# A change to a kernel

A Trainium2 kernel in raw Bass. Each change is traced through the code before it is run; then its result is given, and at the end why.

## The inputs

The reference program's inputs, by name, type and shape:

~~~text
x: float32 [32, 128, 128]
ctx_1024: float32 [32, 128, 128]
g_xattn: float32 [1]
g_ffn: float32 [1]
L0_xattn_W_q: float32 [16, 128, 8]
L0_xattn_W_k: float32 [16, 128, 8]
L0_xattn_W_v: float32 [16, 128, 8]
L0_xattn_W_o: float32 [128, 128]
L0_xattn_b_o: float32 [128]
L0_ffn_W1: float32 [512, 128]
L0_ffn_b1: float32 [512]
L0_ffn_W2: float32 [128, 512]
L0_ffn_b2: float32 [128]
~~~

## The kernel

This version passes the check below.

~~~python
from contextlib import ExitStack
import concourse.bass as bass
from concourse import mybir
P = 128
D = 128
B = 32
H = 16
DK = D // H
FF = 4 * D
FC = FF // P
NPART = 3
PROD = NPART * NPART * DK
MROW = 96
QUAD = 4
UNITS = H // QUAD
PAIRS = H // 2
VW = 2 * DK + 1
BODY = 6
LEAD, LAG = 5, 4
RING = 6
FIRST = LAG + 1
LOOPS = (B - LEAD - 1 - FIRST) // BODY
LAST = FIRST + LOOPS * BODY
GROUP = 4
GROUPS = B // GROUP
CTX = 3
XFIRST, XNEXT = 2, 8
LN_EPS = 1e-5
TWO_ONES = 1 + 0x3F80 / 2 ** 23
ALU = mybir.AluOpType
ACT = mybir.ActivationFunctionType
AX = mybir.AxisListType
F32 = mybir.dt.float32
BF16 = mybir.dt.bfloat16
assert BODY % RING == 0 and BODY % (2 * CTX) == 0 and B % CTX == CTX - 1
def entry(T, m):
    return m if isinstance(T, int) else T * BODY + m
def live(T, m):
    return not isinstance(T, int) or 0 <= m < B
def steps(T, m, per=1, part=None):
    part = per if part is None else part
    if isinstance(T, int):
        return 0 if m < 0 else per * m + part if m < B else per * B
    assert per * m + part > 0
    return T * (BODY * per) + (per * m + part)
def after(eng, sem, T, m, per=1, part=None):
    value = steps(T, m, per, part)
    if not isinstance(value, int) or value > 0:
        eng.wait_ge(sem, value)
def transfers(T, m, ring, per=1):
    if isinstance(T, int):
        return 0 if m < 0 else 16 * per * (m // ring + 1)
    assert m // ring + 1 > 0
    return T * (16 * per * (BODY // ring)) + 16 * per * (m // ring + 1)
def landed(eng, sems, T, m, per=1):
    value = transfers(T, m, len(sems), per)
    if not isinstance(value, int) or value > 0:
        eng.wait_ge(sems[m % len(sems)], value)
def periods(eng, period):
    for n in range(-LEAD - 1, FIRST):
        period(0, n)
    with eng.Fori(0, LOOPS) as T:
        for n in range(FIRST, FIRST + BODY):
            period(T, n)
    for n in range(LAST, B + LAG):
        period(0, n)
def build(nc, x, ctxT, W_attn, W_ffn, gates, biases, out, part_dram):
    with ExitStack() as es:
        def sb(name, shape, dt=F32):
            return es.enter_context(nc.sbuf_tensor(name, shape, dt))
        def ps(name, shape, dt=F32):
            return es.enter_context(nc.psum_tensor(name, shape, dt))
        def sem(name):
            return es.enter_context(nc.semaphore(name))
        xs = sb("xs", [P, B, D])
        ctx_sb = sb("ctx_sb", [D, 2 * CTX, P])
        x2T = sb("x2T", [D, B * P])
        w_attn = sb("w_attn", [D, 4, D])
        wq, wk, wv, wo = (w_attn[:, i] for i in range(4))
        w_ffn = sb("w_ffn", [P, 2 * FF + FC])
        w1, w2, b1_sb = w_ffn[:, 0:FF], w_ffn[:, FF:2 * FF], w_ffn[:, 2 * FF:]
        tern = sb("tern", [P, 2, FF])
        wsum = sb("wsum", [P, 2])
        wscale = sb("wscale", [P, 3, 2])
        gate = sb("gate", [P, 2])
        tgate = sb("tgate", [P, 2])
        brow = sb("brow", [1, 2 * D])
        brest = sb("brest", [1, 2, 2 * D])
        bsplit = sb("bsplit", [1, NPART, 2 * D], BF16)
        bparts = sb("bparts", [NPART, 2 * D], BF16)
        ones3 = sb("ones3", [NPART, P], BF16)
        ones = sb("ones", [P, P])
        ident = sb("ident", [P, P])
        identb = sb("identb", [P, P], BF16)
        mhalf = sb("mhalf", [P, 1])
        st1 = sb("st1", [P, 2, 6])
        mv1 = sb("mv1", [P, 2, 2])
        nv1 = sb("nv1", [P, 2, 2])
        rs1 = sb("rs1", [P, 2])
        xh = sb("xh", [P, 2, D])
        xhT = sb("xhT", [D, 2, P])
        parts = sb("parts", [P, 2, 2, NPART, P], BF16)
        rest = sb("rest", [P, 2, 2, P])
        qa = sb("qa", [P, RING, H, P], BF16)
        ka = sb("ka", [P, RING, H, P], BF16)
        va = sb("va", [P, RING, PAIRS, VW])
        nmax = sb("nmax", [P, 2, H])
        nrest = sb("nrest", [P, 2, 2, H])
        npart = sb("npart", [P, 2, P // H, H], BF16)
        zeros = sb("zeros", [P, 2 * P])
        nT = sb("nT", [NPART * H, 2, P], BF16)
        probs = sb("probs", [P, 2, UNITS, QUAD * P])
        oT = sb("oT", [P, 2, 4 * P])
        rden = sb("rden", [P, 2, H])
        on = sb("on", [P, 2, D])
        onT = sb("onT", [D, 2, P])
        x2 = sb("x2", [P, 2, D])
        st2 = sb("st2", [P, 2, 6])
        mv2 = sb("mv2", [P, 2, 2])
        nv2 = sb("nv2", [P, 2, 2])
        rs2 = sb("rs2", [P, 2])
        xh2 = sb("xh2", [P, 2, D])
        hT = sb("hT", [P, 2, FC, GROUP * P])
        res = sb("res", [P, 2, GROUP, D])
        pS = [ps(f"pS{i}", [P, QUAD * P]) for i in range(2)]
        pT = [ps(f"pT{i}", [P, QUAD * P]) for i in range(2)]
        pO = ps("pO", [P, 4 * P])
        pR = ps("pR", [P, 4 * P])
        pA = ps("pA", [P, 4 * P])
        pB = ps("pB", [P, 4 * P])
        pAb = pA[:, :].bitcast(BF16)
        hbank = [pS[0], pS[1], pT[0], pT[1]]
        ybank = [pO, pR]
        x_in = [sem(f"x_in{i}") for i in range(3)]
        ctx_in = [sem(f"ctx_in{i}") for i in range(2)]
        proj_in, w_in, small_in, bias_in = sem("proj_in"), sem("w_in"), sem("small_in"), sem("bias_in")
        parts_stored = [sem(f"parts_stored{i}") for i in range(3)]
        aug_loaded = [sem(f"aug_loaded{i}") for i in range(RING)]
        max_loaded = [sem(f"max_loaded{i}") for i in range(2)]
        out_stored = [sem(f"out_stored{i}") for i in range(2)]
        ident_zero, ident_made, identb_made, consts_made = (
            sem("ident_zero"), sem("ident_made"), sem("identb_made"), sem("consts_made"))
        q_pad, k_pad = sem("q_pad"), sem("k_pad")
        va_made, pO_made = sem("va_made"), sem("pO_made")
        gates_made, bias_step, bias_split = sem("gates_made"), sem("bias_step"), sem("bias_split")
        wsum_made, wtotal_made, wstep, w_made = sem("wsum_made"), sem("wtotal_made"), sem("wstep"), sem("w_made")
        scored, keyed, pv_done = sem("scored"), sem("keyed"), sem("pv_done")
        o_turned, on_turned, wo_done = sem("o_turned"), sem("on_turned"), sem("wo_done")
        max_turned, xh_turned, projected, xh2_turned = sem("max_turned"), sem("xh_turned"), sem("projected"), sem("xh2_turned")
        reduced, bn1_done, mv1_done, stats1 = sem("reduced"), sem("bn1_done"), sem("mv1_done"), sem("stats1")
        xh_made, rest_made, rden_made, on_made = sem("xh_made"), sem("rest_made"), sem("rden_made"), sem("on_made")
        x2_made, bn2_done, mv2_done, stats2 = sem("x2_made"), sem("bn2_done"), sem("mv2_done"), sem("stats2")
        exped, max_copied, o_copied, on_copied = sem("exped"), sem("max_copied"), sem("o_copied"), sem("on_copied")
        xh_copied, v_copied, first_made, x2_kept, xh2_copied = (
            sem("xh_copied"), sem("v_copied"), sem("first_made"), sem("x2_kept"), sem("xh2_copied"))
        nsplit, max_split, rs1_made, mid_made, parts_made, rs2_made, xh2_made = (
            sem("nsplit"), sem("max_split"), sem("rs1_made"), sem("mid_made"), sem("parts_made"), sem("rs2_made"),
            sem("xh2_made"))
        hidden, gelued, y_done, res_made = sem("hidden"), sem("gelued"), sem("y_done"), sem("res_made")
        x_dram = x.rearrange("b s d -> s b d")
        out_dram = out.rearrange("(g b) s d -> g s b d", b=GROUP)
        block = es.enter_context(nc.Block())
        @block.sync
        def _(sp):
            def load_context(T, m):
                after(sp, projected, T, m - CTX - 1)
                first, group = max(m, 0), (m + 1) // CTX
                slot = (first + 1) % (2 * CTX)
                count = m + CTX - first
                sp.dma_start(ctx_sb[:, slot:slot + count], ctxT[:, bass.ds(entry(T, first), count), :]
                             ).then_inc(ctx_in[group % 2], 16)
            edges = [0, XFIRST, XNEXT, B]
            for i in range(3):
                part = slice(edges[i], edges[i + 1])
                sp.dma_start(xs[:, part, :], x_dram[:, part, :]).then_inc(x_in[i], 16)
                if i < 2:
                    load_context(0, i * CTX - 1)
            def period(T, n):
                m = n + LEAD - 2
                if live(T, m):
                    if isinstance(T, int) and m < RING:
                        sp.wait_ge(q_pad, m + 1)
                        sp.wait_ge(k_pad, m + 1)
                    dslot = m % 3
                    landed(sp, parts_stored, T, m)
                    qsrc = part_dram[dslot, 0].rearrange("i (k h) s -> (i k) (h s)", k=DK)
                    ksrc = part_dram[dslot, 1].rearrange("j (k h) s -> k j (h s)", k=DK)
                    sp.dma_start(qa[0:PROD, m % RING], qsrc.unsqueeze(1).to_broadcast([NPART * DK, NPART, H * P])
                                 ).then_inc(aug_loaded[m % RING], 16)
                    for i in range(NPART):
                        rows = slice(i * NPART * DK, (i + 1) * NPART * DK)
                        sp.dma_start(ka[rows, m % RING], ksrc).then_inc(aug_loaded[m % RING], 16)
                m = n + 1
                if live(T, m):
                    after(sp, max_copied, T, m)
                    sp.dma_start(qa[MROW:MROW + NPART, m % RING], nT[:, m % 2]).then_inc(max_loaded[m % 2], 16)
                m = n + LEAD - 1
                if live(T, m):
                    after(sp, parts_made, T, m)
                    sp.dma_start(part_dram[m % 3].rearrange("w i r s -> r (w i) s"),
                                 parts[:, m % 2].rearrange("p w i s -> p (w i) s")).then_inc(parts_stored[m % 3], 16)
                if live(T, n + LEAD + CTX) and (n + LEAD) % CTX == CTX - 1 and n >= -LEAD:
                    load_context(T, n + LEAD + CTX)
                if isinstance(T, int) and n == -3:
                    sp.wait_ge(bias_split, 1)
                    sp.dma_start(bparts[:, :], bsplit[:, :, :]).then_inc(bias_in, 16)
            periods(sp, period)
            def store(T, g):
                group = g if isinstance(T, int) else T * 2 + g
                sp.wait_ge(res_made, group + 1)
                sp.dma_start(out_dram[group], res[:, g % 2]).then_inc(out_stored[g % 2], 16)
            with sp.Fori(0, GROUPS // 2) as T:
                for g in range(2):
                    store(T, g)
            for g in range(2):
                sp.wait_ge(out_stored[g], 16 * (GROUPS // 2))
        @block.gpsimd
        def _(pool):
            pool.memset(ident[:, :], 0.0).then_inc(ident_zero, 1)
            pool.wait_ge(ident_zero, 1)
            pool.affine_select(out=ident[:, :], in_=ident[:, :], compare_op=ALU.not_equal, fill=1.0, base=0,
                               pattern=[[-1, P]], channel_multiplier=1).then_inc(ident_made, 1)
            pool.memset(zeros[:, :], 0.0).then_inc(consts_made, 1)
            pool.memset(npart[:, :, :, :], 0.0).then_inc(consts_made, 1)
            pool.memset(mhalf[:, :], -0.5).then_inc(consts_made, 1)
            pool.wait_ge(consts_made, 3)
            def period(T, n):
                m = n + LEAD + 1
                if isinstance(T, int) and m < RING:
                    after(pool, rs1_made, T, m - 1)
                    pool.memset(qa[64:P, m].rearrange("p h s -> p (h s)").bitcast(F32), 0.0).then_inc(q_pad, 1)
                    pool.wait_ge(q_pad, m + 1)
                m = n + 1
                if live(T, m):
                    s = m % 2
                    after(pool, reduced, T, m, UNITS)
                    after(pool, max_turned, T, m - 2)
                    pool.tensor_tensor(npart[:, s, 0], nmax[:, s], zeros[:, 0:H], ALU.add).then_inc(nsplit, 1)
                    after(pool, nsplit, T, m, 4, 1)
                    pool.tensor_tensor(nrest[:, s, 0], nmax[:, s], npart[:, s, 0], ALU.subtract).then_inc(nsplit, 1)
                    after(pool, nsplit, T, m, 4, 2)
                    pool.tensor_tensor(npart[:, s, 1], nrest[:, s, 0], zeros[:, 0:H], ALU.add).then_inc(nsplit, 1)
                    after(pool, nsplit, T, m, 4, 3)
                    pool.tensor_tensor(npart[:, s, 2], nrest[:, s, 0], npart[:, s, 1], ALU.subtract
                                       ).then_inc(nsplit, 1)
                m = n + LEAD - 1
                s = m % 2
                if live(T, m):
                    after(pool, rest_made, T, m)
                    landed(pool, parts_stored, T, m - 2)
                    pool.tensor_tensor(parts[:, s, :, 1], rest[:, s], zeros[:, :].rearrange("p (w s) -> p w s", w=2),
                                       ALU.add).then_inc(mid_made, 1)
                k = n - 3
                if live(T, k):
                    after(pool, stats2, T, k)
                    pool.tensor_tensor(rs2[:, k % 2:k % 2 + 1], nv2[:, k % 2, 1:2], mhalf[:, :], ALU.pow
                                       ).then_inc(rs2_made, 1)
                    after(pool, rs2_made, T, k)
                if live(T, m):
                    after(pool, mid_made, T, m)
                    pool.tensor_tensor(parts[:, s, :, 2], rest[:, s], parts[:, s, :, 1], ALU.subtract
                                       ).then_inc(parts_made, 1)
                if live(T, k):
                    pool.tensor_scalar(xh2[:, k % 2], x2[:, k % 2], nv2[:, k % 2, 0:1], rs2[:, k % 2:k % 2 + 1],
                                       ALU.add, ALU.mult).then_inc(xh2_made, 1)
                m = n + LEAD + 1
                if live(T, m):
                    s = m % 2
                    after(pool, stats1, T, m)
                    pool.tensor_tensor(rs1[:, s:s + 1], nv1[:, s, 1:2], mhalf[:, :], ALU.pow).then_inc(rs1_made, 1)
            periods(pool, period)
        @block.scalar
        def _(act):
            act.dma_start(w_attn[:, :, :], W_attn).then_inc(proj_in, 16)
            act.dma_start(gate[:, :], gates.partition_broadcast(P)).then_inc(small_in, 16)
            act.dma_start(brow[:, :], biases).then_inc(small_in, 16)
            act.dma_start(w_ffn[:, :], W_ffn).then_inc(w_in, 16)
            act.wait_ge(small_in, 16 * 2)
            act.activation(tgate[:, :], gate[:, :], ACT.Tanh).then_inc(gates_made, 1)
            act.wait_ge(va_made, 1)
            def exp(T, n, u):
                if not live(T, n):
                    return
                after(act, keyed, T, n, UNITS, u + 1)
                after(act, pv_done, T, n - 2, 2, u // 2 + 1)
                act.activation(probs[:, n % 2, u], pT[u % 2][:, :], ACT.Exp, scale=float(DK) ** -0.5
                               ).then_inc(exped, 1)
            def period(T, n):
                exp(T, n - 1, 2)
                m = n - 2
                if live(T, m):
                    after(act, pv_done, T, m, 2)
                    after(act, o_turned, T, m - 2)
                    act.copy(oT[:, m % 2], pO[:, :]).then_inc(o_copied, 1)
                exp(T, n - 1, 3)
                m = n + 1
                if live(T, m):
                    s = m % 2
                    after(act, max_turned, T, m)
                    landed(act, max_loaded, T, m - 2)
                    act.copy(nT[:, s], pAb[0:NPART * H, 0:P]).then_inc(max_copied, 1)
                exp(T, n, 0)
                m = n - 4
                if live(T, m):
                    after(act, xh2_turned, T, m)
                    e = entry(T, m)
                    act.copy(x2T[:, bass.ds(e * P, P)], pB[:, 0:P]).then_inc(xh2_copied, 1)
                m = n + LEAD
                if live(T, m):
                    after(act, xh_turned, T, m)
                    act.copy(xhT[:, m % 2], pA[:, 0:P]).then_inc(xh_copied, 1)
                m = n - 3
                if live(T, m):
                    after(act, x2_made, T, m)
                    act.copy(xs[:, entry(T, m), :], x2[:, m % 2]).then_inc(x2_kept, 1)
                exp(T, n, 1)
                m = n - 2
                if live(T, m):
                    after(act, on_turned, T, m)
                    act.copy(onT[:, m % 2], pB[:, 0:P]).then_inc(on_copied, 1)
                m = n + LEAD
                if live(T, m):
                    after(act, projected, T, m)
                    stored_before(act, T, m)
                    act.copy(parts[:, m % 2, :, 0], pA[:, 0:2 * P].rearrange("p (w s) -> p w s", w=2)
                             ).then_inc(first_made, 1)
                    after(act, pv_done, T, m - RING, 2)
                    act.copy(va[:, m % RING, :, 0:2 * DK],
                             pA[:, 2 * P:3 * P].rearrange("p (j w) -> p j w", j=PAIRS)).then_inc(v_copied, 1)
            def stored_before(eng, T, m):
                landed(eng, parts_stored, T, m - 2)
            periods(act, period)
            def gelu(T, g):
                group = g if isinstance(T, int) else T * 2 + g
                for c in range(FC):
                    act.wait_ge(hidden, group * FC + (c + 1))
                    if not isinstance(T, int) or g >= 2:
                        act.wait_ge(y_done, group - 1)
                    act.activation(hT[:, g % 2, c], hbank[c][:, :], ACT.Gelu, bias=b1_sb[:, c:c + 1]
                                   ).then_inc(gelued, 1)
            gelu(0, 0)
            gelu(0, 1)
            with act.Fori(1, GROUPS // 2) as T:
                for g in range(2):
                    gelu(T, g)
        @block.vector
        def _(dve):
            dve.memset(ones3[:, :], 1.0).then_inc(identb_made, 1)
            dve.memset(va[:, :, :, :], 1.0).then_inc(va_made, 1)
            dve.wait_ge(ident_made, 1)
            dve.tensor_copy(identb[:, :], ident[:, :]).then_inc(identb_made, 1)
            def split_biases():
                dve.wait_ge(small_in, 16 * 2)
                dve.tensor_copy(bsplit[:, 0], brow[:, :]).then_inc(bias_step, 1)
                dve.wait_ge(bias_step, 1)
                dve.tensor_tensor(brest[:, 0], brow[:, :], bsplit[:, 0], ALU.subtract).then_inc(bias_step, 1)
                dve.wait_ge(bias_step, 2)
                dve.tensor_copy(bsplit[:, 1], brest[:, 0]).then_inc(bias_step, 1)
                dve.wait_ge(bias_step, 3)
                dve.tensor_tensor(bsplit[:, 2], brest[:, 0], bsplit[:, 1], ALU.subtract).then_inc(bias_split, 1)
            def weight_sums():
                dve.wait_ge(w_in, 16)
                dve.memset(ones[:, :], 1.0)
                dve.memset(pO[:, :], 0.0).then_inc(pO_made, 1)
                for i, w in enumerate((w1, w2)):
                    ins = dve.tensor_reduce(wsum[:, i:i + 1], w[:, :], AX.X, ALU.add, apply_absolute_value=True)
                ins.then_inc(wsum_made, 1)
            def ternary():
                dve.wait_ge(wtotal_made, 1)
                dve.tensor_scalar(wscale[:, 0], pR[:, 0:2], 1.0 / (D * FF), 1e-8, ALU.mult, ALU.max).then_inc(wstep, 1)
                dve.wait_ge(wstep, 1)
                dve.tensor_scalar(wscale[:, 1], wscale[:, 0], 0.5, None, ALU.mult).then_inc(wstep, 1)
                dve.tensor_scalar(wscale[:, 2], wscale[:, 0], -0.5, None, ALU.mult).then_inc(wstep, 1)
                dve.wait_ge(wstep, 3)
                for i, w in enumerate((w1, w2)):
                    step = 3 + 3 * i
                    dve.tensor_scalar(tern[:, 0], w[:, :], wscale[:, 1, i:i + 1], None, ALU.is_gt).then_inc(wstep, 1)
                    dve.wait_ge(wstep, step + 1)
                    dve.scalar_tensor_tensor(out=tern[:, 1], in0=w[:, :], scalar=wscale[:, 2, i:i + 1],
                                             in1=tern[:, 0], op0=ALU.is_lt, op1=ALU.subtract).then_inc(wstep, 1)
                    dve.wait_ge(wstep, step + 2)
                    dve.tensor_tensor(tern[:, 0], w[:, :], tern[:, 1], ALU.add).then_inc(wstep, 1)
                    dve.wait_ge(wstep, step + 3)
                    dve.tensor_tensor(w[:, :], w[:, :], tern[:, 0], ALU.subtract).then_inc(w_made, 1)
                    dve.wait_ge(w_made, i + 1)
            def row_max(T, m, u):
                if not live(T, m):
                    return
                after(dve, scored, T, m, UNITS, u + 1)
                if u == 0:
                    after(dve, nsplit, T, m - 2, 4)
                dve.tensor_reduce(nmax[:, m % 2, u * QUAD:(u + 1) * QUAD],
                                  pS[u % 2][:, :].rearrange("p (h s) -> p h s", h=QUAD), AX.X, ALU.max,
                                  negate=True).then_inc(reduced, 1)
            def statistics(T, k, m):
                if live(T, k):
                    dve.bn_aggr(mv2[:, k % 2], st2[:, k % 2]).then_inc(mv2_done, 1)
                if live(T, m):
                    dve.bn_aggr(mv1[:, m % 2], st1[:, m % 2]).then_inc(mv1_done, 1)
                for e, mv, nv, agg, done in ((k, mv2, nv2, mv2_done, stats2), (m, mv1, nv1, mv1_done, stats1)):
                    if live(T, e):
                        after(dve, agg, T, e)
                        dve.tensor_scalar(nv[:, e % 2, 0:1], mv[:, e % 2, 0:1], -1.0, None, ALU.mult)
                        dve.tensor_scalar(nv[:, e % 2, 1:2], mv[:, e % 2, 1:2], LN_EPS, None, ALU.add
                                          ).then_inc(done, 1)
            def period(T, n):
                m = n + LEAD + 1
                if isinstance(T, int) and m < RING:
                    dve.memset(ka[64:P, m].rearrange("p h s -> p (h s)").bitcast(F32), TWO_ONES).then_inc(k_pad, 1)
                row_max(T, n + 2, 0)
                m = n + LEAD - 1
                if live(T, m):
                    s = m % 2
                    after(dve, first_made, T, m)
                    after(dve, v_copied, T, m)
                    after(dve, parts_made, T, m - 2)
                    dve.tensor_tensor(rest[:, s], pA[:, 0:2 * P].rearrange("p (w s) -> p w s", w=2),
                                      parts[:, s, :, 0], ALU.subtract).then_inc(rest_made, 1)
                row_max(T, n + 2, 1)
                m = n + LEAD
                if live(T, m):
                    after(dve, rs1_made, T, m)
                    after(dve, xh_turned, T, m - 2)
                    dve.tensor_scalar(xh[:, m % 2], xs[:, entry(T, m), :], nv1[:, m % 2, 0:1], rs1[:, m % 2:m % 2 + 1],
                                      ALU.add, ALU.mult).then_inc(xh_made, 1)
                m = n - 3
                if live(T, m):
                    s = m % 2
                    if isinstance(T, int) and m == 0:
                        dve.wait_ge(gates_made, 1)
                    after(dve, wo_done, T, m)
                    after(dve, xh2_made, T, m - 2)
                    after(dve, x2_kept, T, m - 2)
                    dve.scalar_tensor_tensor(out=x2[:, s], in0=pB[:, 0:P], scalar=tgate[:, 0:1],
                                             in1=xs[:, entry(T, m), :], op0=ALU.mult, op1=ALU.add).then_inc(x2_made, 1)
                    after(dve, x2_made, T, m)
                    dve.bn_stats(st2[:, s], x2[:, s]).then_inc(bn2_done, 1)
                    after(dve, bn2_done, T, m)
                row_max(T, n + 2, 2)
                m = n - 2
                if live(T, m):
                    s = m % 2
                    after(dve, o_turned, T, m)
                    den = pR[:, :].rearrange("p (b c) -> p b c", b=2)[:, :, 2 * DK:2 * P]
                    den = den.rearrange("p b (r c) -> p b r c", r=2)[:, :, :, 0:97:32]
                    dve.reciprocal(rden[:, s].rearrange("p (b r j) -> p b r j", b=2, r=2), den).then_inc(rden_made, 1)
                    after(dve, rden_made, T, m)
                    dve.tensor_tensor(on[:, s].rearrange("p (h k) -> p h k", h=H),
                                      pR[:, :].rearrange("p (h c) -> p h c", h=H)[:, :, 0:DK],
                                      rden[:, s].unsqueeze(2).to_broadcast([P, H, DK]), ALU.mult
                                      ).then_inc(on_made, 1)
                m = n + LEAD + 1
                if live(T, m):
                    if isinstance(T, int) and m in (0, XFIRST, XNEXT):
                        dve.wait_ge(x_in[(0, XFIRST, XNEXT).index(m)], 16)
                    dve.bn_stats(st1[:, m % 2], xs[:, entry(T, m), :]).then_inc(bn1_done, 1)
                    after(dve, bn1_done, T, m)
                row_max(T, n + 2, 3)
                statistics(T, n - 3, n + LEAD + 1)
                if isinstance(T, int) and n == -4:
                    split_biases()
                    weight_sums()
                if isinstance(T, int) and n == -3:
                    ternary()
            periods(dve, period)
            def residual(T, g):
                group = g if isinstance(T, int) else T * 2 + g
                dve.wait_ge(y_done, group + 1)
                if not isinstance(T, int):
                    dve.wait_ge(out_stored[g], T * 16)
                dve.scalar_tensor_tensor(out=res[:, g], in0=ybank[g][:, :].rearrange("p (b d) -> p b d", b=GROUP),
                                         scalar=tgate[:, 1:2], in1=xs[:, bass.ds(group * GROUP, GROUP), :],
                                         op0=ALU.mult, op1=ALU.add).then_inc(res_made, 1)
            dve.wait_ge(x2_kept, B)
            residual(0, 0)
            residual(0, 1)
            with dve.Fori(1, GROUPS // 2) as T:
                for g in range(2):
                    residual(T, g)
        @block.tensor
        def _(pe):
            pe.wait_ge(ident_made, 1)
            pe.wait_ge(identb_made, 2)
            pe.wait_ge(proj_in, 16)
            def scores(T, n, u):
                if not live(T, n):
                    return
                if u == 0:
                    landed(pe, aug_loaded, T, n, 1 + NPART)
                after(pe, reduced, T, n if u >= 2 else n - 1, UNITS, (u - 2) % UNITS + 1)
                for j in range(QUAD):
                    h = u * QUAD + j
                    mm = pe.matmul(pS[u % 2][:, j * P:(j + 1) * P], qa[0:MROW, n % RING, h], ka[0:MROW, n % RING, h],
                                   start=True, stop=True)
                mm.then_inc(scored, 1)
            def keyed_scores(T, n, u):
                if not live(T, n):
                    return
                if u == 0:
                    landed(pe, max_loaded, T, n)
                after(pe, exped, T, n if u >= 2 else n - 1, UNITS, (u - 2) % UNITS + 1)
                for j in range(QUAD):
                    h = u * QUAD + j
                    mm = pe.matmul(pT[u % 2][:, j * P:(j + 1) * P], ka[:, n % RING, h], qa[:, n % RING, h],
                                   start=True, stop=True)
                mm.then_inc(keyed, 1)
            def probs_v(T, n, b):
                if not live(T, n):
                    return
                after(pe, exped, T, n, UNITS, 2 * b + 2)
                if b == 0:
                    if isinstance(T, int) and n == 0:
                        pe.wait_ge(pO_made, 1)
                    after(pe, v_copied, T, n)
                    after(pe, o_copied, T, n - 1)
                for j in range(4):
                    pr = probs[:, n % 2, 2 * b:2 * b + 2, j * P:(j + 1) * P]
                    mm = pe.matmul(pO[32 * j:32 * j + VW, b * 2 * P:(b + 1) * 2 * P].rearrange("p (r s) -> p r s", r=2),
                                   va[:, n % RING, 4 * b + j], pr, start=True, stop=True)
                mm.then_inc(pv_done, 1)
            def turn_o(T, n):
                if not live(T, n):
                    return
                after(pe, o_copied, T, n)
                after(pe, on_made, T, n - 1)
                for b in range(2):
                    for r in range(2):
                        at = b * 2 * P + r * (P - DK)
                        mm = pe.transpose(pR[:, at:at + P], oT[:, n % 2, (2 * b + r) * P:(2 * b + r + 1) * P], ident[:, :])
                mm.then_inc(o_turned, 1)
            def turn_on(T, n):
                if not live(T, n):
                    return
                after(pe, on_made, T, n)
                after(pe, xh2_copied, T, n - 2)
                pe.transpose(pB[:, 0:P], on[:, n % 2], ident[:, :]).then_inc(on_turned, 1)
            def project_out(T, n):
                if not live(T, n):
                    return
                after(pe, on_copied, T, n)
                if isinstance(T, int) and n == 0:
                    pe.wait_ge(bias_in, 16)
                pe.matmul(pB[:, 0:P], onT[:, n % 2], wo[:, :], start=True, stop=False)
                pe.matmul(pB[:, 0:P], ones3[:, :], bparts[:, 0:D], start=False, stop=True).then_inc(wo_done, 1)
            def turn_xh2(T, n):
                if not live(T, n):
                    return
                after(pe, xh2_made, T, n)
                after(pe, x2_made, T, n + 1)
                after(pe, xh2_copied, T, n - 1)
                pe.transpose(pB[:, 0:P], xh2[:, n % 2], ident[:, :]).then_inc(xh2_turned, 1)
            def turn_max(T, n):
                if not live(T, n):
                    return
                after(pe, nsplit, T, n, 4)
                after(pe, rest_made, T, n + 3)
                after(pe, max_copied, T, n - 1)
                pe.transpose(pAb[:, 0:P], npart[:, n % 2].rearrange("p i h -> p (i h)"), identb[:, :]
                             ).then_inc(max_turned, 1)
            def turn_xh(T, n):
                if not live(T, n):
                    return
                after(pe, xh_made, T, n)
                after(pe, rest_made, T, n - 1)
                after(pe, max_copied, T, n - 4)
                pe.transpose(pA[:, 0:P], xh[:, n % 2], ident[:, :]).then_inc(xh_turned, 1)
            def project(T, n):
                if not live(T, n):
                    return
                after(pe, xh_copied, T, n)
                if n == 0 or n % CTX == CTX - 1:
                    landed_group = (n + 1) // CTX
                    pe.wait_ge(ctx_in[landed_group % 2], T * 16 * (BODY // (2 * CTX)) + 16 * (landed_group // 2 + 1))
                ctx_n = ctx_sb[:, (n + 1) % (2 * CTX)]
                pe.matmul(pA[:, 0:P], wq[:, :], xhT[:, n % 2], start=True, stop=True)
                pe.matmul(pA[:, P:2 * P], wk[:, :], ctx_n, start=True, stop=True)
                pe.matmul(pA[:, 2 * P:3 * P], ctx_n, wv[:, :], start=True, stop=True).then_inc(projected, 1)
            def period(T, n):
                scores(T, n + 2, 0)
                keyed_scores(T, n - 1, 2)
                project_out(T, n - 3)
                scores(T, n + 2, 1)
                keyed_scores(T, n - 1, 3)
                probs_v(T, n - 1, 0)
                turn_o(T, n - 2)
                turn_max(T, n + 1)
                scores(T, n + 2, 2)
                keyed_scores(T, n, 0)
                turn_xh2(T, n - 4)
                turn_xh(T, n + LEAD)
                scores(T, n + 2, 3)
                keyed_scores(T, n, 1)
                turn_on(T, n - 2)
                probs_v(T, n - 1, 1)
                project(T, n + LEAD)
                if isinstance(T, int) and n == -4:
                    pe.wait_ge(wsum_made, 1)
                    pe.matmul(pR[:, 0:2], ones[:, :], wsum[:, :], start=True, stop=True).then_inc(wtotal_made, 1)
            periods(pe, period)
            def up(T, g):
                group = g if isinstance(T, int) else T * 2 + g
                if isinstance(T, int) and g == 0:
                    pe.wait_ge(w_made, 2)
                    pe.wait_ge(reduced, B * UNITS)
                    pe.wait_ge(exped, B * UNITS)
                    pe.wait_ge(xh2_copied, B)
                    pe.wait_ge(on_made, B)
                for c in range(FC):
                    if not isinstance(T, int) or g >= 1:
                        pe.wait_ge(gelued, (group - 1) * FC + (c + 1))
                    pe.matmul(hbank[c][:, :], w1[:, c * P:(c + 1) * P], x2T[:, bass.ds(group * GROUP * P, GROUP * P)],
                              start=True, stop=True).then_inc(hidden, 1)
            def down(T, g):
                group = g if isinstance(T, int) else T * 2 + g
                pe.wait_ge(gelued, (group + 1) * FC)
                if not isinstance(T, int) or g >= 2:
                    pe.wait_ge(res_made, group - 1)
                for b in range(GROUP):
                    to = ybank[g % 2][:, b * D:(b + 1) * D]
                    for c in range(FC):
                        pe.matmul(to, hT[:, g % 2, c, b * P:(b + 1) * P], w2[:, c * D:(c + 1) * D],
                                  start=(c == 0), stop=False)
                    mm = pe.matmul(to, ones3[:, :], bparts[:, D:2 * D], start=False, stop=True)
                mm.then_inc(y_done, 1)
            up(0, 0)
            up(0, 1)
            down(0, 0)
            up(0, 2)
            down(0, 1)
            with pe.Fori(1, GROUPS // 2 - 1) as T:
                up(T, 1)
                down(T, 0)
                up(T, 2)
                down(T, 1)
            up(0, GROUPS - 1)
            down(0, GROUPS - 2)
            down(0, GROUPS - 1)
def kernel(**inputs):
    import numpy as np
    import concourse.bacc as bacc
    from concourse.bass_utils import run_bass_kernel_spmd
    a = {k: np.asarray(v) for k, v in inputs.items()}
    W_attn = [a["L0_xattn_W_" + w].transpose(1, 2, 0).reshape(D, D) for w in "qk"]
    W_attn.append(a["L0_xattn_W_v"].reshape(2, 2, 4, D, DK).transpose(3, 0, 2, 1, 4).reshape(D, D))
    W_attn.append(a["L0_xattn_W_o"].T)
    laid = {
        "x": a["x"],
        "ctxT": a["ctx_1024"].transpose(2, 0, 1),
        "W_attn": np.stack(W_attn, 1),
        "W_ffn": np.concatenate([
            a["L0_ffn_W1"].T,
            a["L0_ffn_W2"].T.reshape(FC, P, D).transpose(1, 0, 2).reshape(P, FF),
            a["L0_ffn_b1"].reshape(FC, P).T], 1),
        "gates": np.concatenate([a["g_xattn"], a["g_ffn"]]),
        "biases": np.concatenate([a["L0_xattn_b_o"], a["L0_ffn_b2"]]).reshape(1, 2 * D),
    }
    nc = bacc.Bacc("TRN2", target_bir_lowering=False, num_devices=1)
    arrays, aps = {}, []
    for name, v in laid.items():
        arrays[name] = np.ascontiguousarray(v)
        aps.append(nc.dram_tensor(name, arrays[name].shape, F32, kind="ExternalInput").ap())
    out = nc.dram_tensor("out", (B, P, D), F32, kind="ExternalOutput").ap()
    part_dram = nc.dram_tensor("part_dram", (3, 2, NPART, P, P), BF16, kind="Internal").ap()
    build(nc, *aps, out, part_dram)
    r = run_bass_kernel_spmd(nc, [arrays], core_ids=[0])
    return r.results[0]["out"]
~~~

## The check

Each version is built for the chip and then run in the instruction-level simulator with its race detector on. The run must end, and the outputs must be finite and agree with the reference within bounds. A version can fail by a data race, a semaphore race, a deadlock, NaN or inf, wrong values, a read of memory that it has not written, or a refusal by the build. The simulator fills memory that was never written with NaN and refuses most reads of bytes that still belong to an earlier tile.

## Change 1, to the kernel above

~~~diff
--- before.py
+++ after.py
@@ -16,7 +16,7 @@
 PAIRS = H // 2
 VW = 2 * DK + 1
 BODY = 6
-LEAD, LAG = 5, 4
+LEAD, LAG = 6, 4
 RING = 6
 FIRST = LAG + 1
 LOOPS = (B - LEAD - 1 - FIRST) // BODY
@@ -128,7 +128,7 @@
         pR = ps("pR", [P, 4 * P])
         pA = ps("pA", [P, 4 * P])
         pB = ps("pB", [P, 4 * P])
-        pAb = pA[:, :].bitcast(BF16)
+        pRb = pR[:, :].bitcast(BF16)
         hbank = [pS[0], pS[1], pT[0], pT[1]]
         ybank = [pO, pR]
         x_in = [sem(f"x_in{i}") for i in range(3)]
@@ -146,7 +146,7 @@
         wsum_made, wtotal_made, wstep, w_made = sem("wsum_made"), sem("wtotal_made"), sem("wstep"), sem("w_made")
         scored, keyed, pv_done = sem("scored"), sem("keyed"), sem("pv_done")
         o_turned, on_turned, wo_done = sem("o_turned"), sem("on_turned"), sem("wo_done")
-        max_turned, xh_turned, projected, xh2_turned = sem("max_turned"), sem("xh_turned"), sem("projected"), sem("xh2_turned")
+        max_turned, xh_turned, projected, v_projected, xh2_turned = sem("max_turned"), sem("xh_turned"), sem("projected"), sem("v_projected"), sem("xh2_turned")
         reduced, bn1_done, mv1_done, stats1 = sem("reduced"), sem("bn1_done"), sem("mv1_done"), sem("stats1")
         xh_made, rest_made, rden_made, on_made = sem("xh_made"), sem("rest_made"), sem("rden_made"), sem("on_made")
         x2_made, bn2_done, mv2_done, stats2 = sem("x2_made"), sem("bn2_done"), sem("mv2_done"), sem("stats2")
@@ -163,7 +163,7 @@
         @block.sync
         def _(sp):
             def load_context(T, m):
-                after(sp, projected, T, m - CTX - 1)
+                after(sp, v_projected, T, m - CTX - 1)
                 first, group = max(m, 0), (m + 1) // CTX
                 slot = (first + 1) % (2 * CTX)
                 count = m + CTX - first
@@ -176,6 +176,10 @@
                 if i < 2:
                     load_context(0, i * CTX - 1)
             def period(T, n):
+                m = n + 1
+                if live(T, m):
+                    after(sp, max_copied, T, m)
+                    sp.dma_start(qa[MROW:MROW + NPART, m % RING], nT[:, m % 2]).then_inc(max_loaded[m % 2], 16)
                 m = n + LEAD - 2
                 if live(T, m):
                     if isinstance(T, int) and m < RING:
@@ -190,10 +194,6 @@
                     for i in range(NPART):
                         rows = slice(i * NPART * DK, (i + 1) * NPART * DK)
                         sp.dma_start(ka[rows, m % RING], ksrc).then_inc(aug_loaded[m % RING], 16)
-                m = n + 1
-                if live(T, m):
-                    after(sp, max_copied, T, m)
-                    sp.dma_start(qa[MROW:MROW + NPART, m % RING], nT[:, m % 2]).then_inc(max_loaded[m % 2], 16)
                 m = n + LEAD - 1
                 if live(T, m):
                     after(sp, parts_made, T, m)
@@ -227,9 +227,21 @@
             def period(T, n):
                 m = n + LEAD + 1
                 if isinstance(T, int) and m < RING:
-                    after(pool, rs1_made, T, m - 1)
+                    after(pool, parts_made, T, n + LEAD - 2)
+                    after(pool, rs1_made, T, n + LEAD - 1)
                     pool.memset(qa[64:P, m].rearrange("p h s -> p (h s)").bitcast(F32), 0.0).then_inc(q_pad, 1)
                     pool.wait_ge(q_pad, m + 1)
+                m = n + LEAD
+                if live(T, m):
+                    s = m % 2
+                    after(pool, stats1, T, m)
+                    after(pool, xh_made, T, m - 2)
+                    pool.tensor_tensor(rs1[:, s:s + 1], nv1[:, s, 1:2], mhalf[:, :], ALU.pow).then_inc(rs1_made, 1)
+                k = n - LAG
+                if live(T, k):
+                    after(pool, stats2, T, k)
+                    pool.tensor_tensor(rs2[:, k % 2:k % 2 + 1], nv2[:, k % 2, 1:2], mhalf[:, :], ALU.pow
+                                       ).then_inc(rs2_made, 1)
                 m = n + 1
                 if live(T, m):
                     s = m % 2
@@ -243,6 +255,8 @@
                     after(pool, nsplit, T, m, 4, 3)
                     pool.tensor_tensor(npart[:, s, 2], nrest[:, s, 0], npart[:, s, 1], ALU.subtract
                                        ).then_inc(nsplit, 1)
+                if live(T, k):
+                    after(pool, rs2_made, T, k)
                 m = n + LEAD - 1
                 s = m % 2
                 if live(T, m):
@@ -250,24 +264,13 @@
                     landed(pool, parts_stored, T, m - 2)
                     pool.tensor_tensor(parts[:, s, :, 1], rest[:, s], zeros[:, :].rearrange("p (w s) -> p w s", w=2),
                                        ALU.add).then_inc(mid_made, 1)
-                k = n - 3
                 if live(T, k):
-                    after(pool, stats2, T, k)
-                    pool.tensor_tensor(rs2[:, k % 2:k % 2 + 1], nv2[:, k % 2, 1:2], mhalf[:, :], ALU.pow
-                                       ).then_inc(rs2_made, 1)
-                    after(pool, rs2_made, T, k)
+                    pool.tensor_scalar(xh2[:, k % 2], x2[:, k % 2], nv2[:, k % 2, 0:1], rs2[:, k % 2:k % 2 + 1],
+                                       ALU.add, ALU.mult).then_inc(xh2_made, 1)
                 if live(T, m):
                     after(pool, mid_made, T, m)
                     pool.tensor_tensor(parts[:, s, :, 2], rest[:, s], parts[:, s, :, 1], ALU.subtract
                                        ).then_inc(parts_made, 1)
-                if live(T, k):
-                    pool.tensor_scalar(xh2[:, k % 2], x2[:, k % 2], nv2[:, k % 2, 0:1], rs2[:, k % 2:k % 2 + 1],
-                                       ALU.add, ALU.mult).then_inc(xh2_made, 1)
-                m = n + LEAD + 1
-                if live(T, m):
-                    s = m % 2
-                    after(pool, stats1, T, m)
-                    pool.tensor_tensor(rs1[:, s:s + 1], nv1[:, s, 1:2], mhalf[:, :], ALU.pow).then_inc(rs1_made, 1)
             periods(pool, period)
         @block.scalar
         def _(act):
@@ -293,22 +296,16 @@
                     after(act, o_turned, T, m - 2)
                     act.copy(oT[:, m % 2], pO[:, :]).then_inc(o_copied, 1)
                 exp(T, n - 1, 3)
-                m = n + 1
-                if live(T, m):
-                    s = m % 2
-                    after(act, max_turned, T, m)
-                    landed(act, max_loaded, T, m - 2)
-                    act.copy(nT[:, s], pAb[0:NPART * H, 0:P]).then_inc(max_copied, 1)
                 exp(T, n, 0)
+                m = n + LEAD
+                if live(T, m):
+                    after(act, xh_turned, T, m)
+                    act.copy(xhT[:, m % 2], pA[:, 0:P]).then_inc(xh_copied, 1)
                 m = n - 4
                 if live(T, m):
                     after(act, xh2_turned, T, m)
                     e = entry(T, m)
                     act.copy(x2T[:, bass.ds(e * P, P)], pB[:, 0:P]).then_inc(xh2_copied, 1)
-                m = n + LEAD
-                if live(T, m):
-                    after(act, xh_turned, T, m)
-                    act.copy(xhT[:, m % 2], pA[:, 0:P]).then_inc(xh_copied, 1)
                 m = n - 3
                 if live(T, m):
                     after(act, x2_made, T, m)
@@ -318,12 +315,21 @@
                 if live(T, m):
                     after(act, on_turned, T, m)
                     act.copy(onT[:, m % 2], pB[:, 0:P]).then_inc(on_copied, 1)
+                m = n + 1
+                if live(T, m):
+                    s = m % 2
+                    after(act, max_turned, T, m)
+                    landed(act, max_loaded, T, m - 2)
+                    act.copy(nT[:, s], pRb[0:NPART * H, 0:P]).then_inc(max_copied, 1)
                 m = n + LEAD
                 if live(T, m):
                     after(act, projected, T, m)
                     stored_before(act, T, m)
                     act.copy(parts[:, m % 2, :, 0], pA[:, 0:2 * P].rearrange("p (w s) -> p w s", w=2)
                              ).then_inc(first_made, 1)
+                m = n + LEAD - 1
+                if live(T, m):
+                    after(act, v_projected, T, m)
                     after(act, pv_done, T, m - RING, 2)
                     act.copy(va[:, m % RING, :, 0:2 * DK],
                              pA[:, 2 * P:3 * P].rearrange("p (j w) -> p j w", j=PAIRS)).then_inc(v_copied, 1)
@@ -412,7 +418,7 @@
                 if live(T, m):
                     s = m % 2
                     after(dve, first_made, T, m)
-                    after(dve, v_copied, T, m)
+                    after(dve, v_copied, T, m - 1)
                     after(dve, parts_made, T, m - 2)
                     dve.tensor_tensor(rest[:, s], pA[:, 0:2 * P].rearrange("p (w s) -> p w s", w=2),
                                       parts[:, s, :, 0], ALU.subtract).then_inc(rest_made, 1)
@@ -523,6 +529,7 @@
                     return
                 after(pe, o_copied, T, n)
                 after(pe, on_made, T, n - 1)
+                after(pe, max_copied, T, n + 2)
                 for b in range(2):
                     for r in range(2):
                         at = b * 2 * P + r * (P - DK)
@@ -553,28 +560,30 @@
                 if not live(T, n):
                     return
                 after(pe, nsplit, T, n, 4)
-                after(pe, rest_made, T, n + 3)
-                after(pe, max_copied, T, n - 1)
-                pe.transpose(pAb[:, 0:P], npart[:, n % 2].rearrange("p i h -> p (i h)"), identb[:, :]
+                after(pe, on_made, T, n - 3)
+                pe.transpose(pRb[:, 0:P], npart[:, n % 2].rearrange("p i h -> p (i h)"), identb[:, :]
                              ).then_inc(max_turned, 1)
             def turn_xh(T, n):
                 if not live(T, n):
                     return
                 after(pe, xh_made, T, n)
                 after(pe, rest_made, T, n - 1)
-                after(pe, max_copied, T, n - 4)
+                after(pe, v_copied, T, n - 2)
                 pe.transpose(pA[:, 0:P], xh[:, n % 2], ident[:, :]).then_inc(xh_turned, 1)
             def project(T, n):
-                if not live(T, n):
-                    return
-                after(pe, xh_copied, T, n)
-                if n == 0 or n % CTX == CTX - 1:
-                    landed_group = (n + 1) // CTX
-                    pe.wait_ge(ctx_in[landed_group % 2], T * 16 * (BODY // (2 * CTX)) + 16 * (landed_group // 2 + 1))
-                ctx_n = ctx_sb[:, (n + 1) % (2 * CTX)]
-                pe.matmul(pA[:, 0:P], wq[:, :], xhT[:, n % 2], start=True, stop=True)
-                pe.matmul(pA[:, P:2 * P], wk[:, :], ctx_n, start=True, stop=True)
-                pe.matmul(pA[:, 2 * P:3 * P], ctx_n, wv[:, :], start=True, stop=True).then_inc(projected, 1)
+                if live(T, n):
+                    after(pe, xh_copied, T, n)
+                    if n == 0 or n % CTX == CTX - 1:
+                        group = (n + 1) // CTX
+                        pe.wait_ge(ctx_in[group % 2], T * 16 * (BODY // (2 * CTX)) + 16 * (group // 2 + 1))
+                    pe.matmul(pA[:, 0:P], wq[:, :], xhT[:, n % 2], start=True, stop=True)
+                    pe.matmul(pA[:, P:2 * P], wk[:, :], ctx_sb[:, (n + 1) % (2 * CTX)], start=True, stop=True
+                              ).then_inc(projected, 1)
+                if live(T, n - 1):
+                    if not live(T, n):
+                        pe.wait_ge(rest_made, B)
+                    pe.matmul(pA[:, 2 * P:3 * P], ctx_sb[:, n % (2 * CTX)], wv[:, :], start=True, stop=True
+                              ).then_inc(v_projected, 1)
             def period(T, n):
                 scores(T, n + 2, 0)
                 keyed_scores(T, n - 1, 2)
@@ -583,14 +592,14 @@
                 keyed_scores(T, n - 1, 3)
                 probs_v(T, n - 1, 0)
                 turn_o(T, n - 2)
-                turn_max(T, n + 1)
                 scores(T, n + 2, 2)
                 keyed_scores(T, n, 0)
+                turn_xh(T, n + LEAD)
                 turn_xh2(T, n - 4)
-                turn_xh(T, n + LEAD)
                 scores(T, n + 2, 3)
                 keyed_scores(T, n, 1)
                 turn_on(T, n - 2)
+                turn_max(T, n + 1)
                 probs_v(T, n - 1, 1)
                 project(T, n + LEAD)
                 if isinstance(T, int) and n == -4:
~~~

### Trace

1. The hunks, in order.
- `LEAD` 5→6: moves every `n + LEAD` index; `LOOPS = 20 // 6 = 3`, `LAST = 23`, first period -7.
- `pAb` becomes `pRb`: the max transpose moves from bank `pA` to bank `pR`.
- New semaphore `v_projected`; `load_context` waits on it.
- SP: the max-row load into `qa[96:99]` moves to the head of the period.
- Pool: new waits before the `qa` memset; `rs1` moves to entry `n + 6`; `rs2` and `xh2` move to `k = n - 4`.
- ACT: the `xhT` copy comes earlier, the `nT` copy later and from `pRb`; the `va` copy takes entry `n + 5` under `v_projected`.
- DVE: `rest` waits on `v_copied` of `m - 1`.
- PE: `turn_o` gains `max_copied`; `turn_max` waits on `on_made`; `turn_xh` on `v_copied`; `project(n)` writes q and k of `n`, then v of `n - 1`; the period is reordered.

2. Loop bounds. The largest entry in the loop is `12 + 10 + 7 = 29`, below 32. The smallest `m` given to `steps` in the loop is 0 (n = 5: `xh2_made` of `n - 5`), so the assert sees 1 > 0. The `x_in` wait for entry 8 falls at n = 1, in the unrolled part.

3. Context ring. `load_context` runs at n = -4, -1, 2 (m = 5, 8, 11), then n = 5, 8 in the loop; the last has entry 29 and count 3. The load m = 5 fills slots 0..2, which held entries 0 and 1, and waits for `v_projected >= 2`, the v matmul of entry 1, the last reader. The load m = 8 replaces entries 2..4 after `v_projected >= 5`. In `project` at n = 11, group 4 waits for `ctx_in[0] >= 16T + 48`, the third load on that semaphore at T = 0. The counts agree.

4. Bank `pR`. In period n, `turn_o(n-2)` writes it and DVE reads it for `rden` and `on`. `turn_max(n+1)` waits for `on_made` of `n - 2`; ACT reads `pRb` after `max_turned`. The next `turn_o(n-1)` waits for `max_copied` of `n + 1`, capped at 32 in the tail. Could `turn_max(0)` at n = -1 hit the read of `pR[:, 0:2]` in `ternary`? It waits for `nsplit >= 4`, behind `reduced >= 4` from DVE period -2. DVE passed `dve.wait_ge(wstep, 1)` at n = -3, so that read had completed. The chain holds from end to end.

5. `qa`/`ka` ring. SP period n loads entry `n + 4` over entry `n - 2`, last read by `keyed_scores(n-2, 3)` in PE period n - 1. The moved block makes SP wait first for `max_copied` of `n + 1`, which follows `max_turned` in PE period n. The Trainium skill, "PSUM — Partial Sum Buffer", states that matmuls start and complete in program order. At n = 2, entry 6 replaces entry 0 after `max_copied >= 4`. Entry `n + 1` is live whenever `n + 4 >= 6` is live. Closed by that wait.

6. `part_dram`. The store of `n + 5` overwrites `n + 2`. It waits for `parts_made`, behind `rest_made` of `n + 5`. DVE issues that after `row_max(n+2, 0)` has waited on `scored`, and PE waited there for `aug_loaded` of `n + 2`. The old loads have landed.

7. Pool moves. `rs1(m)` overwrites the slot that `xh(m-2)` read, and `after(pool, xh_made, T, m - 2)` guards it. `rs2(k)` and `xh2(k)` follow `stats2(k)`; DVE made `x2(k)` after `xh2_made(k-2)` and `wo_done(k)`, and the latter comes after `turn_xh2(k-2)` on PE. `xh2(k)` still reads `rs2` behind `after(pool, rs2_made, T, k)`. The memset at n = -2 waits for `parts_made >= 3` and `rs1_made >= 4`, both from Pool period -3.

8. Deadlock. `turn_xh2(n-4)` needs Pool period n, which needs `reduced(n+1)`, `max_turned(n-1)`, `parts_stored(n+3)` from earlier periods and `rest_made(n+5)`, which needs only `scores(n+2, 0)` and ACT period n - 1. `turn_max(n+1)` needs `on_made(n-2)`, behind `turn_o` and `scores(n+2, 2)`, both earlier in the PE period. `keyed_scores(n, 0)` needs the max load of SP period n - 1, behind ACT period n - 1. No cycle appears.

9. Bank `pA`, `[128, 512]` fp32, is one 2 KiB bank. `turn_xh(m)` waits for `rest_made(m-1)` and `v_copied(m-2)`; `project(m)` waits for `xh_copied(m)`. DVE `rest(m)` waits for `first_made(m)` and `v_copied(m-1)`, so both ACT reads and the v matmul precede it. In the tail, `project(32)` at n = 26 writes v of 31 after `rest_made >= 32`, which itself followed `v_copied(30)`. The `va` copy waits for `v_projected` and for `pv_done` of `n - 1`. These accesses are ordered.

10. One access remains. PE now increments `projected` on the k matmul and only then issues `pe.matmul(pA[:, 2 * P:3 * P], ctx_sb[:, n % (2 * CTX)], wv[:, :], ...)`. ACT runs `after(act, projected, T, m)`, `stored_before`, then `act.copy(parts[:, m % 2, :, 0], pA[:, 0:2 * P]...)`. Is that read ordered against the v matmul?
- m = 0, n = -6: entry -1 is not live, so no v matmul follows.
- m = 1, n = -5: `projected` reaches 2 and ACT may read columns 0..255 while PE writes columns 256..383 for entry 0. `stored_before` for entry -1 waits on nothing. `after(act, v_projected, T, m)` stands after the copy, not before it.
- m = 15, n = 9: the earlier ACT waits, `on_turned(7)` and `max_turned(10)`, name PE work ahead of `project`. `parts_stored(13)` comes from SP period 8, which waits for nothing behind this `project`.
- m = 31, n = 25: the same pair.

The v matmul waits on nothing from ACT after `xh_copied`. Both accesses span all 128 partitions. The same skill page states that a TensorE write and a ScalarE read on one bank and quadrant collide even at disjoint columns. In the old code `projected` sat on the third matmul and covered all three writes. Here the pair is unordered in every period from -5 to 25.

11. Weighing. Counts, rings, `pR` and the wait graph close. The bytes in step 10 are disjoint, so simulated values would probably be right, and the verdict rests on the detector judging by bank, which the check lists among data races. The unordered pair exists on every schedule and is first met at n = -5. The forecast is a PSUM bank conflict on `pA` between the ACT `parts` copy of entry 1 and the v matmul of entry 0.

Verdict before the run: it fails with a data race (chance of passing: 20 in 100).

### Result

The version failed with a data race.

~~~text
PsumBankConflict: PSUM bank conflict (core 0): Activation READ(pA) and the earlier PE WRITE(pA) both use PSUM bank 6, partitions 0-31, and nothing orders them: the earlier instruction is PE instruction #7 and engine Activation is only synchronized with PE instructions through #6.
Prior Instruction I-2783 :  PE Matmult out=[dt.float32@pA_set+256:[[512, 128], [1, 128]]] in=[dt.float32@w_attn_set+256:[[512, 128], [1, 128]], dt.float32@ctx_sb_set+128:[[768, 128], [1, 128]]] start_tensor_calc=True stop_tensor_calc=True tile_size=(128, 128) tile_position=(0, 0)  update:S[v_projected]++1
Current Instruction I-892 : ACT TensorCopy wait:S[projected]>=2 out=[dt.bfloat16@parts_set+768:[[1536, 128], [384, 2], [1, 128]]] in=[dt.float32@pA_set:[[512, 128], [1, 256]]]  update:S[first_made]++1
~~~

## Trying a fix

Step 10 found this: `projected>=2` reaches PE #6, the k matmul of entry 1; #7 is the v matmul of entry 0, also in bank 6. ACT's `parts` copy needs `v_projected` of entry m - 1 first; that leaves PE's new order alone.

~~~diff
--- before.py
+++ after.py
@@ -325,4 +325,5 @@
                 if live(T, m):
                     after(act, projected, T, m)
+                    after(act, v_projected, T, m - 1)
                     stored_before(act, T, m)
                     act.copy(parts[:, m % 2, :, 0], pA[:, 0:2 * P].rearrange("p (w s) -> p w s", w=2)
~~~

The added wait asks for m counts, so it covers the v matmul issued just after the k matmul; at m = 0 it vanishes and `projected` remains. In the loop m - 1 is at least 10, so `steps` accepts it. PE needs nothing from ACT between the two increments, hence no cycle. The `va` copy needs the same count next, and still needs its own wait at n = 26. A hidden second fault is the main risk. Chance of passing: 90 in 100.

The patched version passed the check.

The pass confirms that the missing order behind the v matmul was the fault. It does not show that either wait alone would do, and the patched version was not run on a chip. The patch cures the fault: from entry 1 on, the `parts` copy can no longer overlap the v matmul, and the `projected` wait matters only at entry 0. In `project`, issuing the v matmul after the `xh_copied` wait and before the q matmul would also order the pair.

## Why change 1 failed

Two engines must not use one PSUM bank and quadrant at the same time, even at disjoint columns; the rule comes from the Trainium skill, "PSUM — Partial Sum Buffer". In the passing kernel `projected` sat on the third and last matmul, so its wait covered all three writes. That page states that a chip raises `PSUM_COLLISION`, status 1004, and that colliding reads mostly return wrong data, so an overlap would harm a chip too.

The trace in hindsight. Step 10 decided it. Three statements elsewhere need mending.

Step 11 says the check lists judging by bank among data races; the printed check names no bank rule, and only the result files the bank conflict under that head. Step 1 says `rs1` moves to entry `n + 6`; with `LEAD` at 5 it already took `n + LEAD + 1 = n + 6`, and what moved is its place, from the end of the Pool period to near its head. Step 8 says `rest_made(n+5)` needs only `scores(n+2, 0)` and ACT period n - 1; DVE also waits there for `after(dve, parts_made, T, m - 2)`, entry n + 3, which comes from an earlier Pool period and closes no cycle.

The counts hold on recount: `LOOPS` 20 // 6 = 3, `LAST` 23, largest loop entry 29, `ctx_in[0] >= 48` at n = 11 with T = 0, and the unordered pair from -5 to 25. The message itself shows that the detector judges by bank.

The patched version adds one ACT wait. Its pass agrees with the conclusions of steps 2 to 9, for the simulator alone, but does not prove each sentence in them. The trace named no second fault, and none showed.

To carry over. When a change moves a `then_inc` to an earlier matmul, or adds a matmul after the one that signals, check whether any later matmul writes the same PSUM bank and quadrant that the waiting engine reads or writes, with nothing else ordering the two. Disjoint columns do not make the pair safe.
